# A change to a kernel

A Trainium2 kernel in raw Bass. Each change is traced through the code before it is run; then its result is given, and at the end why.

## The inputs

The reference program's inputs, by name, type and shape:

~~~text
x: float32 [6250, 256]
src: int32 [200000]
dst: int32 [200000]
edge_weight: float32 [200000]
L0_gnn_weight: float32 [256, 256]
L0_gnn_bias: float32 [256]
L0_mix_Wq: float32 [256, 256]
L0_mix_bq: float32 [256]
L0_mix_Wk: float32 [256, 256]
L0_mix_bk: float32 [256]
L0_mix_Wv: float32 [256, 256]
L0_mix_bv: float32 [256]
L0_mix_Wo: float32 [256, 256]
L0_mix_bo: float32 [256]
L0_mix_W1: float32 [256, 1024]
L0_mix_b1: float32 [1024]
L0_mix_W2: float32 [1024, 256]
L0_mix_b2: float32 [256]
L0_mix_ln1_g: float32 [256]
L0_mix_ln1_b: float32 [256]
L0_mix_ln2_g: float32 [256]
L0_mix_ln2_b: float32 [256]
L0_ffn_gamma: float32 [256]
L0_ffn_beta: float32 [256]
L0_ffn_Wr: float32 [256, 8]
L0_ffn_br: float32 [8]
L0_ffn_W1: float32 [8, 256, 512]
L0_ffn_b1: float32 [8, 512]
L0_ffn_W2: float32 [8, 512, 256]
L0_ffn_b2: float32 [8, 256]
~~~

## The kernel

This version passes the check below. Parts that the changes do not touch are left out, as marked.

~~~python
import concourse.bass as bass
from concourse import mybir
from contextlib import ExitStack
F32 = mybir.dt.float32
BF16 = mybir.dt.bfloat16
F16 = mybir.dt.float16
F32R = mybir.dt.float32r
I32 = mybir.dt.int32
I16 = mybir.dt.int16
U32 = mybir.dt.uint32
ALU = mybir.AluOpType
ACT = mybir.ActivationFunctionType
AX = mybir.AxisListType.X
ds = bass.ds
P = 128
# ... lines 16 to 20 left out
DH = D // NH
# ... lines 22 to 27 left out
NB = -(-N // P)
# ... lines 29 to 35 left out
CH = 8
STREAMS = 2
BATCH = JT * CH
NQ = -(-(EDGE_COLS + 1) // BATCH)
# ... lines 40 to 44 left out
RUN = 16
# ... lines 46 to 50 left out
assert (JT * P + NB * (RUN - 1)) // RUN <= KP
# ... lines 52 to 54 left out
ROOM = STREAMS * (RUN - 1)
HALF = 8
UNITS = HALF // 2
NG = (NE + NB * (ROOM + P - 1)) // P
STEPS_G = -(-NG // HALF)
NG = STEPS_G * HALF
# ... lines 61 to 69 left out
NSLOT = NG * P
assert NG % NPART == 0 and NG // NPART <= 512
ZERO_DMAS = 14
assert NSLOT * RECW % (P * ZERO_DMAS) == 0
ZW0 = NSLOT * RECW // (P * ZERO_DMAS)
DUMP = 2048
assert KP * RUN <= DUMP
# ... lines 77 to 103 left out
def wait(eng, sem, value, passed=None):
# ... lines 105 to 108 left out
class Chain:
    def __init__(self, eng, sem, passed=None):
        self.eng, self.sem, self.base, self.off, self.k, self.passed = eng, sem, 0, 0, 0, passed
    def __call__(self, ins, apart=False):
        self.k += 1
        ins.then_inc(self.sem, 1)
        (wait_apart if apart else wait)(self.eng, self.sem, self.off + (self.base + self.k), self.passed)
# ... lines 116 to 118 left out
    def turn(self, i, per):
        self.base, self.off, self.k = self.base + self.k, i * per, 0
    def end_turn(self, per):
        assert self.k == per, (self.k, per)
    def after(self, turns, per):
        self.base, self.off, self.k = self.base + turns * per, 0, 0
def over_turns(eng, chain, first, last, per, body):
    if chain is not None:
        chain.turn(0, 0)
    with eng.Fori(first, last) as i:
        if chain is not None:
            chain.off, chain.k = i * per - first * per, 0
        body(i)
        if chain is not None:
            chain.end_turn(per)
    if chain is not None:
        chain.after(last - first, per)
def over_sort(eng, chain, per, body):
    half = KEPT // 2
    body(0, GB, GB, 2)
    over_turns(eng, chain, 1, half - 1, per, lambda i: body(i, GB, GB, 2))
    body(half - 1, GB, GB, 1)
    over_turns(eng, chain, half, FULL - 1, per, lambda i: body(i, GB, GB, 0))
# ... lines 142 to 148 stand in the diff
    support = nc.dram_tensor("support", (NB * P, D), F32).ap()
    slots = nc.dram_tensor("slots", (NSLOT + STREAMS * DUMP, RECW), BF16).ap()
    xnb = nc.dram_tensor("xnb", (NB * P, D), F32).ap()
    resid = nc.dram_tensor("resid", (NB * P, D), F32).ap()
    routed = nc.dram_tensor("routed", (E * CAP + PT, ZW), F32).ap()
    ctx = ExitStack()
    with ctx:
        def sem(name):
            return ctx.enter_context(nc.semaphore(name))
        def alloc(stack, name, shape, dt=F32):
            return stack.enter_context(nc.sbuf_tensor(name, shape, dt))
        ident = alloc(ctx, "ident", [P, P])
        iota_row = alloc(ctx, "iota_row", [P, P])
        ones = alloc(ctx, "ones", [P, P])
        eps_col = alloc(ctx, "eps_col", [P, 1])
        b1_cols = alloc(ctx, "b1_cols", [P, E, HC])
        ps = [ctx.enter_context(nc.psum_tensor(f"ps{i}", [P, 512], F32)) for i in range(8)]
        early = ExitStack()
        wg_sb = alloc(early, "wg_sb", [P, KC, D])
# ... lines 168 to 171 left out
        w2_sb = alloc(early, "w2_sb", [P, FC, D])
        bkv_b = alloc(early, "bkv_b", [P, 2 * D])
        row_b = alloc(early, "row_b", [P, 7, D])
        bq_col = alloc(early, "bq_col", [P, KC])
        b1_col = alloc(early, "b1_col", [P, FC])
        blockones = alloc(early, "blockones", [P, P])
        mv = alloc(early, "mv", [P, NB, 2])
        rstd = alloc(early, "rstd", [P, NB])
        kvbd = alloc(early, "kvbd", [P, KC, P])
        ksum = alloc(early, "ksum", [P, KC])
        ksel = alloc(early, "ksel", [P, KC, P])
        stats = alloc(early, "stats", [P, GB, 6])
        gmv = alloc(early, "gmv", [P, GB, 2])
        grs = alloc(early, "grs", [P, GB])
        fmv = alloc(early, "fmv", [P, GB, 2])
        frs = alloc(early, "frs", [P, GB])
        gspan = alloc(early, "gspan", [P, 2, NB])
        gcol = alloc(early, "gcol", [P, 1])
        sorting = ExitStack()
# ... lines 191 to 196 stand in the diff
        before = alloc(sorting, "before", [P, JT, JT, CH], BF16)
        fresh = alloc(sorting, "fresh", [P, CH, NB + 1])
        k16 = alloc(sorting, "k16", [P, 2])
        zeros = alloc(sorting, "zeros", [P, 800], BF16)
        bkt = alloc(sorting, "bkt", [P, ECP], BF16)
        fields = alloc(sorting, "fields", [P, NQ * JT, NF, CH], BF16)
        raw = ExitStack()
        ea = alloc(raw, "ea", [P, ECP])
        eb = alloc(raw, "eb", [P, ECP])
        ec = alloc(raw, "ec", [P, ECP])
        ed = alloc(raw, "ed", [P, ECP])
        raw.close()
        marks = alloc(sorting, "marks", [P, JT, MROWS, CH], F16)
        piece = alloc(sorting, "piece", [P, JT, KP, CH], BF16)
        spread = alloc(sorting, "spread", [P, JT, RUN, NF, CH], BF16)
        onehot = [alloc(sorting, f"onehot{k}", [P, JT, NB, CH], BF16) for k in range(2)]
        place = alloc(sorting, "place", [P, JT, RUN, CH], BF16)
        same = alloc(sorting, "same", [P, JT, JT, CH], BF16)
        rec = [alloc(sorting, f"rec{k}", [P, CH, RUN, RECW], BF16) for k in range(2)]
        st_pos = [alloc(sorting, f"st_pos{k}", [P, CH], I32) for k in range(2)]
        tot = alloc(sorting, "tot", [P, STREAMS, NB])
# ... lines 218 to 224 stand in the diff
        reach = alloc(sorting, "reach", [P, CH, NB + 1])
        top_shift = alloc(sorting, "top_shift", [P, CH])
        rank = alloc(sorting, "rank", [P, NB, CH], F16)
        pos_i = alloc(sorting, "pos_i", [P, BATCH], I32)
        low_i = alloc(sorting, "low_i", [P, BATCH], I32)
        low_b = alloc(sorting, "low_b", [P, BATCH], BF16)
        high_b = alloc(sorting, "high_b", [P, BATCH], BF16)
        xin = alloc(sorting, "xin", [P, GB, D])
        xn1 = alloc(sorting, "xn1", [P, GB, D])
        xnT1 = alloc(sorting, "xnT1", [P, KC, GB * P])
        shift1 = alloc(sorting, "shift1", [P, GB])
        sup_sb = alloc(sorting, "sup_sb", [P, GB, D])
        tally = alloc(sorting, "tally", [P, NQ * CH, NB], F16)
        flags = alloc(sorting, "flags", [P, KEPT, JT * NB * CH], BF16)
        blank = alloc(sorting, "blank", [P, ZW0 // RECW, RECW], BF16)
        sorting.close()
        dest_i = alloc(early, "dest_i", [P, NG], I32)
        raws = [alloc(early, f"raws{a}", [P, WT, RECW], BF16) for a in range(2)]
        t_bits = alloc(early, "t_bits", [P, 3, WT], I32)
        t_dst = [alloc(early, f"t_dst{a}", [P, WT], I32) for a in range(2)]
# ... lines 245 to 269 left out
        R = alloc(early, "R", [P, NB + 1, D])
# ... lines 271 to 277 left out
        tok_all = alloc(late, "tok_all", [P, NB], I32)
# ... lines 279 to 294 left out
        run = alloc(late, "run", [P, GB + 1, E])
# ... lines 296 to 298 left out
        pos_r = [alloc(late, f"pos_r{r}", [P, TOPK, GB], I32) for r in range(ZB)]
        tail_f = alloc(late, "tail_f", [P, E])
        tail_i = alloc(late, "tail_i", [P, E], I32)
        filled_i = alloc(late, "filled_i", [P, E], I32)
# ... lines 303 to 310 left out
        expert_i = alloc(late, "expert_i", [P, NPAIR], I32)
        row_i = alloc(late, "row_i", [P, NPAIR], I32)
# ... lines 313 to 338 left out
        z_ready = sem("z_ready")
        oh_done = sem("oh_done")
        oh_read = sem("oh_read")
        tot_done = sem("tot_done")
        gspan_done = sem("gspan_done")
        gcol_done = sem("gcol_done")
        idx_done = sem("idx_done")
        t1v_done = sem("t1v_done")
        op_done = sem("op_done")
        sorted_ = sem("sorted")
        rec_done = sem("rec_done")
        var_done = sem("var_done")
        std_done = sem("std_done")
        xn_done = sem("xn_done")
        tr_done = sem("tr_done")
        trc_done = sem("trc_done")
        kv_done = sem("kv_done")
        kraw_done = sem("kraw_done")
        v_read = sem("v_read")
# ... lines 358 to 363 stand in the diff
        sup_done = sem("sup_done")
        sup_read = sem("sup_read")
        sup_stored = sem("sup_stored")
        kvacc_done = sem("kvacc_done")
        kvbd_done = sem("kvbd_done")
        iota_done = sem("iota_done")
        flags_done = sem("flags_done")
        flags_summed = sem("flags_summed")
        dest_done = sem("dest_done")
        xa_in = sem("xa_in")
        xf_in = sem("xf_in")
        conv_done = sem("conv_done")
        is_low_done = sem("is_low_done")
        hot_done = sem("hot_done")
        kxn_done = sem("kxn_done")
        ktr_done = sem("ktr_done")
        ktrc_done = sem("ktrc_done")
        scale_done = sem("scale_done")
        summed = sem("summed")
# ... lines 383 to 450 left out
        SCAT_ALL = NQ * CH // STREAMS * 16
# ... lines 452 to 454 left out
        def flagged(q, k, kept):
            if kept:
                return flags[:, ds(q, 1), :].rearrange("p a (j b c) -> p (a j) b c", b=NB, c=CH)
# ... lines 458 to 470 left out
        def _(sp):
            split = P * EDGE_COLS
            sp.wait_ge(e_ready, 1)
            for buf, a in ((eb[:, :].bitcast(I32), src), (ea[:, :].bitcast(I32), dst), (ec[:, :], edge_weight)):
# ... lines 475 to 477 left out
            def load_x(to, g, nb, done):
                if nb == GB:
                    sp.dma_start(to[:, :, :], x[ds(g * (GB * P), GB * P), :].rearrange("(t p) d -> p t d", p=P)).then_inc(done, 16)
# ... lines 481 to 486 left out
            for n, a in enumerate((bo, b2, ln1_g, ln1_b, ln2_g, ln2_b, gnn_b)):
# ... lines 488 to 501 left out
            sp.dma_start(R[:, :, :].rearrange("p a d -> p (a d)").bitcast(BF16).rearrange("p (a w) -> p a w", w=800),
                         zeros[:, None, :].to_broadcast([P, (NB + 1) * D // 400, 800])).then_inc(r_zero, 16)
            for s in range(STREAMS):
                sp.wait_ge(scattered[s], SCAT_ALL)
            sp.wait_ge(sup_stored, STORES)
            table = slots[0:NSLOT, :].rearrange("(g p) c -> p g c", p=P)
# ... lines 508 to 524 left out
            def load_expert(e):
                for n, (w, chunks) in enumerate(((eW1, KC), (eW2, HC))):
                    sp.dma_start(w_all[:, e, n, :].rearrange("p (c n) -> p c n", c=chunks),
                                 w[e, :, :].rearrange("(c p) n -> p c n", p=P)).then_inc(weights_in, 16)
            def first_tail_loads():
# ... lines 530 to 536 left out
                for k, a in enumerate((gamma, beta)):
# ... lines 538 to 599 left out
            def load_pair(i):
# ... lines 601 to 610 left out
                sp.dma_start(zt[i % RING][:, :, :], routed[ds(row, PT), :].rearrange("(t p) c -> p t c", p=P)).then_inc(zt_in[i % RING], 16)
            for i in range(AHEAD):
                load_pair(i)
            for i in range(NPAIR):
                k, j = i // STEP, i % STEP
                if i + AHEAD < NPAIR:
                    load_pair(i + AHEAD)
                if i == 1:
                    store_v(LEAD)
                    load_xb(LEAD + 2)
                    load_y(LEAD + 2)
                if k + LEAD < FULL and j == 2:
                    store_v(k + LEAD + 1)
                    load_xb(k + LEAD + 3)
                    load_y(k + LEAD + 3)
            sp.wait_ge(y_added, 32 * NPAIR)
        @block.gpsimd
        def _(pool):
            seq = Chain(pool, pool_seq)
# ... lines 630 to 635 stand in the diff
                      [[1, ZW0 // RECW]], base=0, channel_multiplier=0).then_inc(z_ready, 1)
# ... lines 637 to 642 stand in the diff
            pool.iota(k16[:, 0:1], [[0, 1]], base=0, channel_multiplier=1, allow_small_or_imprecise_dtypes=True)
            pool.iota(iota_b[:, :, :], [[1, NB], [0, CH]], base=0, channel_multiplier=0,
                      allow_small_or_imprecise_dtypes=True).then_inc(consts, 1)
            pool.affine_select(out=ident[:, :], in_=ones[:, :], compare_op=ALU.is_equal, fill=0.0, base=0,
                               pattern=[[-1, P]], channel_multiplier=1)
            pool.iota(iota_k[:, :, :], [[RUN, KP], [0, CH]], base=0, channel_multiplier=0, allow_small_or_imprecise_dtypes=True)
            pool.iota(iota_r[:, :, :], [[1, RUN], [0, CH]], base=0, channel_multiplier=0, allow_small_or_imprecise_dtypes=True)
            pool.memset(before[:, :, :, :], 0.0)
            seq(pool.memset(fresh[:, :, :], 1.0))
            for j in range(1, JT):
                pool.memset(before[:, j, 0:j, :], 1.0)
# ... lines 654 to 661 stand in the diff
            pool.affine_select(out=bv3, in_=bv3, compare_op=ALU.is_ge, fill=0.0, base=DH - 1,
                               pattern=[[DH, P // DH], [0, DH]], channel_multiplier=-1).then_inc(consts, 1)
            pool.wait_ge(slots_zero, 16 * ZERO_DMAS)
            def scatter(q, k):
                wait_apart(pool, idx_done, q + 1, pool_passed)
                for c in range(CH):
                    s = c % STREAMS
                    if c % (CH // 2) == 0:
                        wait_apart(pool, rec_done, q * 2 + (c // (CH // 2) + 1), pool_passed)
                    if c >= STREAMS or not (isinstance(q, int) and q == 0):
                        wait_apart(pool, scattered[s], q * (16 * CH // STREAMS) + 16 * (c // STREAMS), pool_passed)
                    pool.indirect_dma_start(
                        out=slots, out_offset=bass.IndirectOffsetOnAxis(ap=st_pos[k][0:KP, c:c + 1], axis=0),
                        in_=rec[k][0:KP, c, :, :].rearrange("p r f -> p (r f)"), in_offset=None).then_inc(scattered[s], 16)
            def pair(i, nb, nxt, kept):
                for k in range(2):
                    scatter(i * 2 + k, k)
            over_sort(pool, None, 0, pair)
            for s in range(STREAMS):
# ... lines 681 to 683 left out
            pool.iota(iota_x[:, :, :], [[1, P], [0, HALF]], base=0, channel_multiplier=0, allow_small_or_imprecise_dtypes=True)
            pool.iota(iota_g, [[1, NG]], base=0, channel_multiplier=0, allow_small_or_imprecise_dtypes=True).then_inc(iota_done, 1)
# ... lines 686 to 698 left out
            pool.affine_select(out=tri_l[:, :], in_=ones[:, :], compare_op=ALU.is_gt, fill=0.0, base=0,
                               pattern=[[1, P]], channel_multiplier=-1)
            for t in range(2):
                pool.iota(empty[:, t, TOK:TOK + 1].bitcast(I32), [[0, 1]], base=NB * P + t, channel_multiplier=2)
            pool.iota(tok_all[:, :], [[P, NB]], base=0, channel_multiplier=1)
            pool.iota(part_col[:, :], [[0, 1]], base=0, channel_multiplier=2, allow_small_or_imprecise_dtypes=True)
            seq(pool.iota(first_row[:, :], [[CAP, E]], base=0, channel_multiplier=0, allow_small_or_imprecise_dtypes=True))
            pool.sem_inc(const_l, 1)
            pool.dma_start(routed[E * CAP:E * CAP + PT, :].rearrange("(t p) c -> p t c", p=P), empty[:, :, :]).then_inc(empty_in, 16)
            def send(g, first, last):
                pool.wait_ge(place_done, g + 1)
                for n in range(first, min(last, TOPK * blocks(g))):
# ... lines 711 to 714 left out
            def send_tails(first, last):
                pool.wait_ge(tail_done, 1)
                for e in range(first, last):
# ... lines 718 to 720 left out
            def add_pair(i):
# ... lines 722 to 729 left out
                for t in range(2):
                    pool.indirect_dma_start(
                        out=out, out_offset=bass.IndirectOffsetOnAxis(ap=zt[i % RING][:, t, TOK:TOK + 1].bitcast(I32), axis=0),
# ... lines 733 to 752 left out
        def _(pe):
# ... lines 754 to 756 left out
            pe.matmul(counts, lhsT=zeros[:, 0:P], rhs=zeros[:, 0:NB * CH], start=True, stop=False)
            def flat(q, k, j, kept):
                return flagged(q, k, kept)[:, j, :, :].rearrange("p b c -> p (b c)")
            def sum_tally(q):
                pe.wait_ge(tallied, q + 1)
                pe.matmul(counts, lhsT=ident_h[:, :], rhs=tally[:, ds(q * CH, CH), :].rearrange("p c b -> p (c b)"),
                          start=False, stop=False, skip_group_check=True)
            def add_counts(i, kept):
                for k in range(2):
                    pe.wait_ge(oh_done, i * 2 + (k + 1))
                    for j in range(JT):
                        last = pe.matmul(ps[k][:, 0:NB * CH], lhsT=ones_bf[:, :], rhs=flat(i * 2 + k, k, j, kept),
                                         start=(j == 0), stop=(j == JT - 1))
                    last.then_inc(oh_read, 1)
                    if k == 1 or not (isinstance(i, int) and i == 0):
                        sum_tally(i * 2 + (k - 1))
            add_counts(0, True)
            over_turns(pe, None, 1, KEPT // 2, 0, lambda i: add_counts(i, True))
            over_turns(pe, None, KEPT // 2, PAIRS, 0, lambda i: add_counts(i, False))
            sum_tally(NQ - 1)
            pe.matmul(counts, lhsT=zeros[:, 0:P], rhs=zeros[:, 0:NB * CH], start=False, stop=True).then_inc(tot_done, 1)
            pe.wait_ge(consts, 2)
            pe.wait_ge(gspan_done, 1)
            pe.matmul(ps[6][0:NB, 0:1], lhsT=gspan[:, 0, :], rhs=ident[:, 0:1], start=True, stop=True).then_inc(gcol_done, 1)
            def transposes(nb, source, banks, done):
                for c in range(KC):
# ... lines 783 to 793 stand in the diff
            def sort(q, k, halves=(0, 1)):
                if 0 in halves:
                    pe.wait_ge(op_done, q + 1)
                for c in range(halves[0] * (CH // 2), halves[-1] * (CH // 2) + CH // 2):
                    half, o = c // (CH // 2), c % (CH // 2) * (RUN * NF)
                    if o == 0 and not (isinstance(q, int) and q == 0):
                        pe.wait_ge(rec_done, q * 2 + (half - 1))
                    for j in range(JT):
                        last = pe.matmul(ps[2 + half][0:KP, o:o + RUN * NF], lhsT=piece[:, j, :, c], rhs=spread[:, j, :, :, c],
                                         start=(j == 0), stop=(j == JT - 1))
                    if c % (CH // 2) == CH // 2 - 1:
                        last.then_inc(sorted_, 1)
            def products(i, j):
                if j == 0:
                    pe.wait_ge(trc_done, i + 1)
                if j >= 2 or not (isinstance(i, int) and i == 0):
                    pe.wait_ge(sup_read, i * GB + (j - 1))
                for c in range(KC):
                    last = pe.matmul(ps[5 + j % 2][:, 0:D], lhsT=xnT1[:, c, j * P:(j + 1) * P], rhs=wg_sb[:, c, :],
                                     start=(c == 0), stop=(c == KC - 1))
                last.then_inc(sup_done, 1)
            def turn(i, nb):
                pe.wait_ge(xn_done, i + 1)
                if not (isinstance(i, int) and i == 0):
# ... lines 818 to 871 left out
            def accumulate(b):
                n = P if b < NB - 1 else LASTN
                pe.wait_ge(kphi_done, b + 1)
                for c in range(KC):
                    last = pe.matmul(ps[7][:, c * (P + 4):c * (P + 4) + P + 1], lhsT=kphi[0:n, b % 2, c * P:(c + 1) * P],
                                     rhs=vaug[0:n, b % 2, c, 0:P + 1], start=False, stop=False, skip_group_check=True)
# ... lines 878 to 1019 left out
            def down(i, e):
# ... lines 1021 to 1023 left out
                for t in range(2):
                    for f in range(HC):
                        last = pe.matmul(ps[3][:, t * D:(t + 1) * D], lhsT=h_t[q][:, f, t * P:(t + 1) * P],
                                         rhs=w_all[:, ds(e, 1), 1, f * D:(f + 1) * D].rearrange("p e n -> p (e n)"),
# ... lines 1028 to 1047 left out
        def _(act):
            act.wait_ge(z_ready, 2)
            for k in range(ZERO_DMAS):
                act.dma_start(slots[0:NSLOT, :].rearrange("(p a t) c -> a p (t c)", p=P, a=ZERO_DMAS)[k, :, :],
# ... lines 1052 to 1056 left out
            for q in range(NQ):
                act.wait_ge(oh_read, q + 1)
                act.activation(tally[:, q * CH:(q + 1) * CH, :], ps[q % 2][:, 0:NB * CH].rearrange("p (b c) -> p c b", c=CH),
# ... lines 1060 to 1069 left out
            def pack(q, k):
                for half in range(2):
                    act.wait_ge(sorted_, q * 2 + (half + 1))
                    if half == 0 and not (isinstance(q, int) and q < 2):
                        for s in range(STREAMS):
                            act.wait_ge(scattered[s], q * (16 * CH // STREAMS) - 16 * CH // STREAMS)
                    act.activation(rec[k][0:KP, half * (CH // 2):(half + 1) * (CH // 2), :, :],
                                   ps[2 + half][0:KP, 0:CH // 2 * RUN * NF].rearrange("p (c r f) -> p c r f", r=RUN, f=NF),
                                   ACT.Copy).then_inc(rec_done, 1)
            def count(q):
                if not (isinstance(q, int) and q == 0):
                    act.wait_ge(t1v_done, q)
                act.activation(nrun[:, :, 1:NB + 1], tally[:, ds(q * CH, CH), :], ACT.Copy,
                               bias=(RUN - 1) / (2.0 * RUN), scale=1.0 / RUN).then_inc(parted, 1)
                act.wait_ge(parted, q + 1)
                act.activation(nrun[:, :, 1:NB + 1], nrun[:, :, 1:NB + 1], ACT.Copy, bias=WHOLE).then_inc(counted, 1)
            def take(i, j, nb):
                act.wait_ge(sup_done, i * GB + (j + 1))
                if j == 0 and not (isinstance(i, int) and i == 0):
                    act.wait_ge(sup_stored, i * 16)
                act.activation(sup_sb[:, j, :], ps[5 + j % 2][:, 0:D], ACT.Copy).then_inc(sup_read, 1)
                if j == nb - 1:
                    act.wait_ge(sup_read, i * GB + nb)
                    act.dma_start(support[ds(i * (GB * P), nb * P), :].rearrange("(t p) d -> p t d", p=P),
# ... lines 1094 to 1097 left out
            def normalise(i, nb):
                act.wait_ge(scale_done, i + 1)
                if not (isinstance(i, int) and i == 0):
# ... lines 1101 to 1104 left out
            def pair(i, nb, nxt, kept):
                if not (isinstance(i, int) and i == 0):
# ... lines 1107 to 1219 left out
            def take_up(i):
# ... lines 1221 to 1226 left out
                act.activation(w1_sel[q][:, :], w_all[:, ds(e, 1), 0, :].rearrange("p e n -> p (e n)"), ACT.Copy).then_inc(w1_done, 1)
# ... lines 1228 to 1247 left out
        def _(dve):
            seq = Chain(dve, dve_seq, dve_passed)
            srci, dsti, shifted = [e[:, :].bitcast(I32) for e in (eb, ea, ed)]
# ... lines 1251 to 1255 left out
            weight = ec[:, :].bitcast(I32)
            seq(dve.tensor_scalar(out=shifted, in0=srci, scalar1=7, scalar2=None, op0=ALU.logical_shift_right))
            seq(dve.tensor_copy(out=bkt[:, :], in_=shifted))
            dve.tensor_scalar(out=srci, in0=srci, scalar1=P - 1, scalar2=None, op0=ALU.bitwise_and)
            dve.tensor_scalar(out=dsti, in0=dsti, scalar1=16, scalar2=MARK, op0=ALU.logical_shift_left, op1=ALU.bitwise_or)
            seq(dve.tensor_scalar(out=shifted, in0=weight, scalar1=6, scalar2=0x180, op0=ALU.logical_shift_right, op1=ALU.bitwise_and))
            seq(dve.tensor_tensor(out=dsti, in0=dsti, in1=srci, op=ALU.bitwise_or))
            dve.tensor_scalar(out=srci, in0=weight, scalar1=20, scalar2=0xE00, op0=ALU.logical_shift_right, op1=ALU.bitwise_and)
            seq(dve.tensor_tensor(out=dsti, in0=dsti, in1=shifted, op=ALU.bitwise_or))
            seq(dve.tensor_tensor(out=dsti, in0=dsti, in1=srci, op=ALU.bitwise_or))
            seq(dve.tensor_scalar(out=weight, in0=weight, scalar1=LOW_BITS, scalar2=MARK, op0=ALU.bitwise_and, op1=ALU.bitwise_or))
# ... lines 1267 to 1271 left out
            def flag(q, k, n, kept=False):
                if not kept:
                    dve.wait_ge(oh_read, n - 1)
                dve.tensor_tensor(out=flagged(q, k, kept),
                                  in0=bkt[:, ds(q * BATCH, BATCH)].rearrange("p (j c) -> p j c", c=CH)[:, :, None, :].to_broadcast([P, JT, NB, CH]),
                                  in1=iota_b[:, None, :, :].to_broadcast([P, JT, NB, CH]), op=ALU.is_equal).then_inc(oh_done, 1)
            over_turns(dve, None, 0, KEPT // 2, 0, lambda i: [flag(i * 2 + k, k, i * 2 + k, True) for k in range(2)])
            over_turns(dve, None, KEPT // 2, PAIRS, 0, lambda i: [flag(i * 2 + k, k, i * 2 + k) for k in range(2)])
            dve.wait_ge(tot_done, 1)
            seq(dve.tensor_reduce(out=tot[:, :, :], in_=ps[7][:, 0:NB * CH].rearrange("p (i s b) -> p s b i", i=CH // STREAMS, s=STREAMS),
                                  axis=AX, op=ALU.add))
            seq(dve.tensor_tensor(out=gcount[:, :], in0=tot[:, 0, :], in1=tot[:, 1, :], op=ALU.add))
            seq(dve.tensor_scalar(out=gint[:, :], in0=gcount[:, :], scalar1=float(ROOM + P - 1), scalar2=None, op0=ALU.add))
            seq(dve.tensor_scalar(out=gint[:, :], in0=gint[:, :], scalar1=P.bit_length() - 1, scalar2=None, op0=ALU.logical_shift_right))
            seq(dve.tensor_copy(out=gcount[:, :], in_=gint[:, :]))
            seq(dve.tensor_tensor_scan(out=gspan[:, 0, :], data0=ones[:, 0:NB], data1=gcount[:, :], initial=0.0,
                                       op0=ALU.mult, op1=ALU.add))
            dve.tensor_tensor(out=gspan[:, 1, :], in0=gspan[:, 0, :], in1=gcount[:, :], op=ALU.subtract).then_inc(gspan_done, 1)
            dve.wait_ge(gspan_done, 1)
            dve.wait_ge(consts, 2)
# ... lines 1292 to 1314 stand in the diff
            def name_places(q, k):
                if not (isinstance(q, int) and q < 2):
                    for s in range(STREAMS):
                        dve.wait_ge(scattered[s], q * (16 * CH // STREAMS) - 16 * CH // STREAMS)
                dve.tensor_scalar(out=st_pos[k][:, :], in0=top_shift[:, :], scalar1=k16[:, 1:2], scalar2=None,
                                  op0=ALU.add).then_inc(idx_done, 1)
            def position(q, k, kept):
                b3 = bkt[:, ds(q * BATCH, BATCH)].rearrange("p (j c) -> p j c", c=CH)
                dve.tensor_tensor(out=same[:, :, :, :], in0=b3[:, :, None, :].to_broadcast([P, JT, JT, CH]),
                                  in1=b3[:, None, :, :].to_broadcast([P, JT, JT, CH]), op=ALU.is_equal)
                dve.wait_ge(oh_read, q + (NQ + 1))
                dve.scalar_tensor_tensor(out=rank[:, :, :], in0=first[:, :, 0:NB].rearrange("p c b -> p b c"), scalar=float(RUN),
                                         in1=ps[1][:, 0:NB * CH].rearrange("p (b c) -> p b c", c=CH),
                                         op0=ALU.mult, op1=ALU.add).then_inc(t1v_done, 1)
                dve.wait_ge(t1v_done, q + 1)
                seq(dve.tensor_tensor(out=marks[:, :, 0:NB, :], in0=flagged(q, k, kept),
                                      in1=rank[:, None, :, :].to_broadcast([P, JT, NB, CH]), op=ALU.mult))
                seq(dve.tensor_tensor(out=marks[:, :, NB:MROWS, :], in0=same[:, :, :, :], in1=before[:, :, :, :], op=ALU.mult))
                for w in (28, 14, 7):
                    seq(dve.tensor_tensor(out=marks[:, :, 0:w, :], in0=marks[:, :, 0:w, :], in1=marks[:, :, w:2 * w, :], op=ALU.add))
# ... lines 1335 to 1337 left out
                seq(dve.tensor_scalar(out=low_i[:, :], in0=pos_i[:, :], scalar1=RUN - 1, scalar2=None, op0=ALU.bitwise_and))
                dve.tensor_tensor(out=high_b[:, :], in0=pos_i[:, :], in1=low_i[:, :], op=ALU.subtract)
                seq(dve.tensor_copy(out=low_b[:, :], in_=low_i[:, :]))
            def spread_out(q, k):
                if not (isinstance(q, int) and q == 0):
                    dve.wait_ge(sorted_, q * 2)
                low3, high3 = [a[:, :].rearrange("p (j c) -> p j c", c=CH)[:, :, None, :] for a in (low_b, high_b)]
                seq(dve.tensor_tensor(out=place[:, :, :, :], in0=low3.to_broadcast([P, JT, RUN, CH]),
                                      in1=iota_r[:, None, :, :].to_broadcast([P, JT, RUN, CH]), op=ALU.is_equal))
                dve.tensor_tensor(out=piece[:, :, :, :], in0=high3.to_broadcast([P, JT, KP, CH]),
                                  in1=iota_k[:, None, :, :].to_broadcast([P, JT, KP, CH]), op=ALU.is_equal)
                dve.tensor_tensor(out=spread[:, :, :, :, :].rearrange("p j r f c -> p (j r) f c"),
                                  in0=place[:, :, :, :].rearrange("p j r c -> p (j r) c")[:, :, None, :].to_broadcast([P, JT * RUN, NF, CH]),
                                  in1=fields[:, ds(q * JT, JT), :, :].rearrange("p j f c -> p j (f c)")[:, :, None, :].to_broadcast([P, JT, RUN, NF * CH]),
                                  op=ALU.mult).then_inc(op_done, 1)
# ... lines 1353 to 1359 left out
            def normalise(i, nb):
                dve.wait_ge(std_done, i + 1)
                seq(dve.reciprocal(out=frs[:, 0:nb], in_=frs[:, 0:nb]))
                dve.tensor_copy(out=mv[:, ds(i * GB, nb), :], in_=fmv[:, 0:nb, :])
                dve.tensor_copy(out=rstd[:, ds(i * GB, nb)], in_=frs[:, 0:nb])
                dve.scalar_tensor_tensor(out=shift1[:, 0:nb], in0=fmv[:, 0:nb, 0], scalar=-1.0, in1=frs[:, 0:nb],
                                         op0=ALU.mult, op1=ALU.mult).then_inc(scale_done, 1)
# ... lines 1367 to 1390 left out
            over_sort(dve, seq, SORT_SEQ, pair)
            def close_keys():
                dve.wait_ge(kvacc_done, 1)
                for c in range(KC):
                    o = c * (P + 4)
                    seq(dve.tensor_copy(out=ksum[:, c:c + 1], in_=ps[7][:, o + P:o + P + 1]))
                    seq(dve.scalar_tensor_tensor(out=kvbd[:, c, :], in0=bkv_b[:, D + c * P:D + (c + 1) * P], scalar=ksum[:, c:c + 1],
                                                 in1=ps[7][:, o:o + P], op0=ALU.mult, op1=ALU.add))
                    dve.tensor_tensor(out=kvbd[:, c, :], in0=kvbd[:, c, :], in1=blockones[:, :], op=ALU.mult)
                for c in range(KC):
                    last = dve.tensor_scalar(out=ksel[:, c, :], in0=blockones[:, :], scalar1=ksum[:, c:c + 1], scalar2=None, op0=ALU.mult)
# ... lines 1402 to 1404 left out
            def convert(w, lo=0, hi=WT):
                a, n = w % 2, min(hi, NG - w * WT)
                words = raws[a][:, :, :].rearrange("p t c -> p (t c)").bitcast(I32).rearrange("p (t c) -> p t c", c=2)
                w_word, word = words[:, lo:n, 0], words[:, lo:n, 1]
                bits = [t_bits[:, k, lo:n] for k in range(3)]
                weight = t_w[a][:, lo:n].bitcast(I32)
# ... lines 1411 to 1416 left out
                dve.tensor_scalar(out=t_dst[a][:, lo:n], in0=word, scalar1=16, scalar2=0x1FFF, op0=ALU.logical_shift_right,
                                  op1=ALU.bitwise_and).then_inc(dst_done, 1)
                dve.tensor_scalar(out=bits[0], in0=word, scalar1=P - 1, scalar2=None, op0=ALU.bitwise_and)
                dve.tensor_scalar(out=bits[1], in0=word, scalar1=6, scalar2=0x6000, op0=ALU.logical_shift_left, op1=ALU.bitwise_and)
                dve.tensor_scalar(out=bits[2], in0=word, scalar1=9, scalar2=29, op0=ALU.logical_shift_right, op1=ALU.logical_shift_left)
                seq(dve.tensor_scalar(out=weight, in0=w_word, scalar1=LOW_BITS, scalar2=None, op0=ALU.bitwise_and))
# ... lines 1423 to 1426 left out
            def select(s):
# ... lines 1428 to 1431 left out
                dve.tensor_tensor(out=is_low[h][:, :, :], in0=iota_x[:, :, :],
                                  in1=t_low[a][:, None, col:col + HALF].to_broadcast([P, P, HALF]), op=ALU.is_equal).then_inc(is_low_done, 1)
            def carry_on(s):
                _, where = nc.values_load_multi_w_load_instructions(dest_i[0:1, s * HALF:(s + 1) * HALF], [mybir.EngineType.DVE], min_val=0, max_val=NB)
                for q in range(UNITS):
                    for t in range(2):
                        g = s * HALF + q * 2 + t
                        there = R[:, ds(where[q * 2 + t], 1), :].rearrange("p a d -> p (a d)")
# ... lines 1440 to 1444 left out
            def widen_keys(g):
# ... lines 1446 to 1448 left out
                for j in range(blocks(g)):
                    b = g * GB + j
                    last = dve.tensor_scalar(out=xn[:, j, :], in0=xa[:, j, :], scalar1=mv[:, b, 0:1], scalar2=rstd[:, b:b + 1],
                                             op0=ALU.subtract, op1=ALU.mult)
# ... lines 1453 to 1462 left out
            def widen(n, nb):
# ... lines 1464 to 1466 left out
                for j in range(nb):
                    b = n * GB + j
                    last = dve.tensor_scalar(out=xn[:, j, :], in0=xa[:, j, :], scalar1=mv[:, b, 0:1], scalar2=rstd[:, b:b + 1],
                                             op0=ALU.subtract, op1=ALU.mult)
# ... lines 1471 to 1488 left out
            def weigh_heads(n, nb, step):
# ... lines 1490 to 1496 left out
                else:
                    seq(dve.reciprocal(out=attnT[:, 1, 0:T], in_=attnT[:, 1, 0:T]))
                    for hh in range(KC):
                        last = dve.tensor_tensor(out=attnT[:, hh, 0:T], in0=ps[6 + hh][:, 0:T], in1=attnT[:, hh, 0:T], op=ALU.mult)
                    last.then_inc(attn_done, 1)
            def add_halves(nb, to, base, banks):
                for q in range(-(-nb // 2)):
                    w = min(2, nb - 2 * q)
                    last = dve.tensor_tensor(out=to[:, 2 * q:2 * q + w, :], in0=base[:, 2 * q:2 * q + w, :],
                                             in1=ps[banks + q][:, 0:w * D].rearrange("p (t d) -> p t d", d=D), op=ALU.add)
                return last
            def layer_norm(n, nb, t, m, r, std_ready, rows_gb, to):
                dve.wait_ge(std_ready, n + 1)
                seq(dve.reciprocal(out=r[:, 0:nb], in_=r[:, 0:nb]))
                for j in range(nb):
                    last = dve.scalar_tensor_tensor(out=t[:, j, :], in0=t[:, j, :], scalar=m[:, j, 0:1], in1=row_b[:, rows_gb[0], :],
                                                    op0=ALU.subtract, op1=ALU.mult)
                seq(last)
                for j in range(nb):
                    last = dve.scalar_tensor_tensor(out=to[:, j, :], in0=t[:, j, :], scalar=r[:, j:j + 1], in1=row_b[:, rows_gb[1], :],
                                                    op0=ALU.mult, op1=ALU.add)
# ... lines 1518 to 1522 left out
            for s in range(STREAMS):
# ... lines 1524 to 1584 left out
            def read(g):
# ... lines 1586 to 1588 left out
                base = xb[g % 2]
                seq(dve.tensor_tensor(out=base[:, 0:nb, :], in0=R[:, g * GB:g * GB + nb, :], in1=base[:, 0:nb, :], op=ALU.add))
                dve.scalar_tensor_tensor(out=y[k][:, 0:nb, :], in0=base[:, 0:nb, :], scalar=0.0, in1=y[k][:, 0:nb, :],
                                         op0=ALU.max, op1=ALU.add).then_inc(v_done, 1)
            def spread_of(g):
# ... lines 1594 to 1601 left out
                dve.tensor_scalar(out=lrs[:, g % 2, 0:nb], in0=lmv[:, g % 2, 0:nb, 1], scalar1=1.0 + EPS, scalar2=EPS * EPS,
                                  op0=ALU.mult, op1=ALU.add).then_inc(var_t, 1)
            def norm(g):
# ... lines 1605 to 1610 left out
                for j in range(nb):
                    last = dve.scalar_tensor_tensor(out=z[:, j, 0:D], in0=y[g % 3][:, j, :], scalar=lmv[:, k, j, 0:1],
                                                    in1=lrow_b[:, 0, :], op0=ALU.subtract, op1=ALU.mult)
                seq(last)
                for j in range(nb):
                    last = dve.scalar_tensor_tensor(out=z[:, j, 0:D], in0=z[:, j, 0:D], scalar=lrs[:, k, j:j + 1],
                                                    in1=lrow_b[:, 1, :], op0=ALU.mult, op1=ALU.add)
# ... lines 1618 to 1630 left out
            def mark(n):
                nb = blocks(n)
                seq(dve.tensor_copy(out=topf[:, 0:nb, :], in_=topi[:, 0:nb, 0:TOPK]))
                for m in range(TOPK):
                    last = dve.tensor_tensor(out=chosen[:, m, 0:nb, :], in0=iota_row[:, None, 0:E].to_broadcast([P, nb, E]),
                                             in1=topf[:, 0:nb, m:m + 1].to_broadcast([P, nb, E]), op=ALU.is_equal)
# ... lines 1637 to 1639 left out
            def weigh_shares(n):
# ... lines 1641 to 1644 left out
                seq(dve.tensor_tensor(out=gw[:, 0:nb, 3], in0=gw[:, 0:nb, 1], in1=gw[:, 0:nb, 2], op=ALU.mult))
                for m in range(TOPK):
                    last = dve.tensor_tensor(out=share[:, m, 0:nb, :], in0=chosen[:, m, 0:nb, :],
                                             in1=gw[:, 0:nb, 2 + m:3 + m].to_broadcast([P, nb, E]), op=ALU.mult)
                seq(last)
                dve.tensor_tensor(out=z[:, 0:nb, D:D + E], in0=share[:, 0, 0:nb, :], in1=share[:, 1, 0:nb, :], op=ALU.add)
                dve.tensor_copy(out=z[:, 0:nb, TOK].bitcast(I32), in_=tok_all[:, n * GB:n * GB + nb])
            def settle(n):
# ... lines 1653 to 1659 left out
                for m in range(TOPK):
                    last = dve.tensor_tensor(out=pick[:, m, 0:nb, :], in0=chosen[:, m, 0:nb, :], in1=rowpos[:, 0:nb, :], op=ALU.mult)
# ... lines 1662 to 1664 left out
            def list_pairs(first, last):
                n, partial = last - first, last == NPAIR
                seq(dve.tensor_tensor(out=filled_i[:, :], in0=run[:, 0, :], in1=first_row[:, :], op=ALU.subtract))
                if partial:
                    seq(dve.tensor_scalar(out=filled_i[:, :], in0=filled_i[:, :], scalar1=float(PT - 1), scalar2=None, op0=ALU.add))
                seq(dve.tensor_scalar(out=filled_i[:, :], in0=filled_i[:, :], scalar1=PT.bit_length() - 1, scalar2=None,
                                      op0=ALU.logical_shift_right))
                seq(dve.tensor_tensor_scan(out=ends[:, :], data0=ones[:, 0:E], data1=filled_i[:, :], initial=0.0, op0=ALU.mult, op1=ALU.add))
                seq(dve.tensor_tensor(out=ends[:, :], in0=ends[:, :], in1=taken[:, :], op=ALU.subtract))
                dve.scalar_tensor_tensor(out=taken[:, :], in0=ends[:, :], scalar=float(STEP), in1=taken[:, :], op0=ALU.min, op1=ALU.add)
                seq(dve.tensor_tensor(out=start[:, :], in0=filled_i[:, :], in1=ends[:, :], op=ALU.subtract))
                seq(dve.scalar_tensor_tensor(out=start[:, :], in0=start[:, :], scalar=float(PT), in1=first_row[:, :], op0=ALU.mult, op1=ALU.add))
# ... lines 1677 to 1680 left out
                seq(dve.tensor_tensor(out=past[:, 0:n, :], in0=past[:, 0:n, :], in1=leap[:, None, :].to_broadcast([P, n, E]), op=ALU.mult))
# ... lines 1682 to 1684 left out
                dve.tensor_scalar(out=row_i[:, first:last], in0=hops[:, 0:n], scalar1=float(E * CAP), scalar2=None, op0=ALU.min)
                dve.tensor_scalar(out=expert_i[:, first:last], in0=count_e[:, 0:n], scalar1=float(E - 1), scalar2=None,
# ... lines 1687 to 1693 left out
            dve.tensor_scalar(out=step_row[:, :], in0=iota_row[:, 0:NPAIR - LAST], scalar1=float(PT), scalar2=None, op0=ALU.mult)
            dve.memset(taken[:, :], 0.0)
            dve.memset(leap[:, E - 1:E], float(E * CAP))
# ... lines 1697 to 1725 left out
            def choose(i):
# ... lines 1727 to 1732 left out
                dve.tensor_copy(out=b1_sel[q][:, :], in_=b1_cols[:, ds(e, 1), :].rearrange("p e f -> p (e f)")).then_inc(picked, 1)
                return e
            def weigh(i, e):
# ... lines 1736 to 1739 left out
                seq(dve.tensor_tensor(out=y_w[q][:, :, :], in0=ps[3][:, :].rearrange("p (t d) -> p t d", d=D),
                                      in1=b2_b[:, ds(e, 1), :].to_broadcast([P, 2, D]), op=ALU.add))
                for t in range(2):
                    last = dve.tensor_scalar(out=y_w[q][:, t, :], in0=y_w[q][:, t, :], scalar1=zt[i % RING][:, t, D:D + E][:, ds(e, 1)],
                                             scalar2=None, op0=ALU.mult)
# ... lines 1745 to 1793 left out
~~~

## The check

Each version is built for the chip and then run in the instruction-level simulator with its race detector on. The run must end, and the outputs must be finite and agree with the reference within bounds. A version can fail by a data race, a semaphore race, a deadlock, NaN or inf, wrong values, a read of memory that it has not written, or a refusal by the build. The simulator fills memory that was never written with NaN and refuses most reads of bytes that still belong to an earlier tile. The race detector takes semaphore waits and drains, with what follows from them, as order. Queue order serves between TensorE's matmuls and transposes, except in the row-tile case below; on another engine it does not order a compute instruction's write after an earlier compute instruction's read, whatever the distance. It also counts as data races, when nothing orders them, two engines on one PSUM bank and 32-partition quadrant, reads included; two matmuls from different row tiles of one tiling mode into one bank and quadrant; and two Pool instructions in which different Q7 cores both read or both write the same 16 partitions, the cores being counted from each operand's start partition. A wait on an engine's compute instruction covers its earlier compute instructions. Most reads of SBUF or PSUM bytes last written under another tensor's name are refused, padding included.

## Change 1, to the kernel above

~~~diff
--- before.py
+++ after.py
@@ -142,7 +142,8 @@
     body(FULL - 1, GB, 1, 0)
     body(FULL, 1, 0, 0)
     body(FULL + 1, 0, 0, 0)
-SORT_SEQ = 34
+SORT_SEQ = 28
+DIGIT = 2048
 WHOLE = float(1 << 23)
 def program(nc, x, src, dst, edge_weight, gnn_w, gnn_b, Wq, bq, Wk, bk, Wv, bv, Wo, bo,
             W1, b1, W2, b2, ln1_g, ln1_b, ln2_g, ln2_b, gamma, beta, Wr, br, eW1, eb1, eW2, eb2, out):
@@ -191,6 +192,7 @@
         tri_bf = alloc(sorting, "tri_bf", [P, P], BF16)
         ones_bf = alloc(sorting, "ones_bf", [P, P], BF16)
         ident_h = alloc(sorting, "ident_h", [P, P], F16)
+        digit_h = alloc(sorting, "digit_h", [P, P], F16)
         iota_b = alloc(sorting, "iota_b", [P, NB, CH], BF16)
         iota_k = alloc(sorting, "iota_k", [P, KP, CH], BF16)
         iota_r = alloc(sorting, "iota_r", [P, RUN, CH], BF16)
@@ -218,7 +220,9 @@
         gcount = alloc(sorting, "gcount", [P, NB])
         gint = alloc(sorting, "gint", [P, NB], I32)
         gbase = alloc(sorting, "gbase", [P, NB])
-        runs = alloc(sorting, "runs", [P, CH + STREAMS, NB + 1])
+        runs = alloc(sorting, "runs", [P, STREAMS, NB + 1])
+        runs_i = alloc(sorting, "runs_i", [P, 3, STREAMS, NB + 1], I32)
+        runs_h = alloc(sorting, "runs_h", [P, 2, STREAMS, NB + 1], F16)
         nrun = alloc(sorting, "nrun", [P, CH, NB + 1], F32)
         first = alloc(sorting, "first", [P, CH, NB + 1])
         shift = alloc(sorting, "shift", [P, CH, NB + 1])
@@ -358,6 +362,8 @@
         parted = sem("parted")
         counted = sem("counted")
         tallied = sem("tallied")
+        starts_done = sem("starts_done")
+        runs_done = sem("runs_done")
         kexp_done = sem("kexp_done")
         kphi_done = sem("kphi_done")
         acc_done = sem("acc_done")
@@ -630,6 +636,7 @@
             pool.memset(zeros[:, :], 0.0).then_inc(z_ready, 1)
             pool.memset(ones_bf[:, :], 1.0)
             seq(pool.memset(ident_h[:, :], 1.0))
+            seq(pool.memset(digit_h[:, :], float(DIGIT)))
             seq(pool.memset(ones[:, :], 1.0))
             seq(pool.memset(blank[:, :, :], 0.0))
             pool.iota(blank[:, :, :].rearrange("p t c -> p (t c)").bitcast(I16).rearrange("p (t c) -> p t c", c=RECW)[:, :, RECW - 1],
@@ -637,6 +644,8 @@
             pool.affine_select(out=tri_bf[:, :], in_=ones_bf[:, :], compare_op=ALU.is_gt, fill=0.0, base=0,
                                pattern=[[1, P]], channel_multiplier=-1)
             seq(pool.affine_select(out=ident_h[:, :], in_=ident_h[:, :], compare_op=ALU.is_equal, fill=0.0, base=0,
+                                   pattern=[[-1, P]], channel_multiplier=1))
+            seq(pool.affine_select(out=digit_h[:, :], in_=digit_h[:, :], compare_op=ALU.is_equal, fill=0.0, base=0,
                                    pattern=[[-1, P]], channel_multiplier=1))
             pool.iota(iota_row[:, :], [[1, P]], base=0, channel_multiplier=0, allow_small_or_imprecise_dtypes=True)
             pool.iota(k16[:, 1:2], [[0, 1]], base=0, channel_multiplier=RUN, allow_small_or_imprecise_dtypes=True)
@@ -654,8 +663,7 @@
             pool.memset(fresh[:, :, 0:1], 0.0)
             pool.memset(nrun[:, :, 0:1], 0.0)
             for s in range(STREAMS):
-                for c in range(s, CH + STREAMS, STREAMS):
-                    pool.memset(runs[:, c, NB:NB + 1], float(NSLOT + s * DUMP))
+                pool.memset(runs[:, s, NB:NB + 1], float(NSLOT + s * DUMP))
             bv3 = blockones[:, :].rearrange("p (h d) -> p h d", d=DH)
             seq(pool.affine_select(out=bv3, in_=ones[:, :].rearrange("p (h d) -> p h d", d=DH), compare_op=ALU.is_ge,
                                    fill=0.0, base=0, pattern=[[-DH, P // DH], [0, DH]], channel_multiplier=1))
@@ -783,11 +791,32 @@
                     for j in range(nb):
                         last = pe.transpose(ps[banks[c]][:, j * P:(j + 1) * P], source[:, j, c * P:(c + 1) * P], ident[:, :])
                 last.then_inc(done, 1)
+            begins = ps[0][:, 0:CH * (NB + 1)].rearrange("p (c b) -> p c b", b=NB + 1)
+            def first_runs():
+                pe.matmul(ps[0][:, 0:CH * (NB + 1)], lhsT=zeros[:, 0:P], rhs=zeros[:, 0:CH * (NB + 1)], start=True, stop=False)
+                pe.wait_ge(starts_done, 1)
+                for c in range(0, CH, STREAMS):
+                    for d, place_value in enumerate((ident_h, digit_h)):
+                        pe.matmul(begins[:, c:c + STREAMS, :], lhsT=place_value[:, :], rhs=runs_h[:, d, :, :],
+                                  start=False, stop=False, skip_group_check=True)
+                for c in range(STREAMS, CH, STREAMS):
+                    pe.matmul(begins[:, c:CH, 0:NB], lhsT=ident_h[:, :], rhs=tally[:, 0:CH - c, :],
+                                     start=False, stop=False, skip_group_check=True)
+                pe.matmul(ps[0][:, 0:CH * (NB + 1)], lhsT=zeros[:, 0:P], rhs=zeros[:, 0:CH * (NB + 1)],
+                          start=False, stop=True).then_inc(runs_done, 1)
+            def next_runs(q):
+                for c in range(0, CH, STREAMS):
+                    last = pe.matmul(begins[:, :, 0:NB], lhsT=ident_h[:, :], rhs=tally[:, ds(q * CH - (CH - c), CH), :],
+                                     start=False, stop=False, skip_group_check=True)
+                last.then_inc(runs_done, 1)
             def ranks(q, k, kept):
+                if isinstance(q, int) and q == 0:
+                    first_runs()
+                else:
+                    pe.wait_ge(t1v_done, q)
+                    next_runs(q)
                 if not kept:
                     pe.wait_ge(oh_done, q + (NQ + 1 - KEPT))
-                if not (isinstance(q, int) and q == 0):
-                    pe.wait_ge(t1v_done, q)
                 for j in range(JT):
                     last = pe.matmul(ps[1][:, 0:NB * CH], lhsT=tri_bf[:, :], rhs=flat(q, k, j, kept), start=(j == 0), stop=(j == JT - 1))
                 last.then_inc(oh_read, 1)
@@ -1292,23 +1321,25 @@
             seq(dve.tensor_scalar(out=runs[:, 0, 0:NB], in0=gspan[:, 1, :], scalar1=float(P), scalar2=None, op0=ALU.mult))
             seq(dve.scalar_tensor_tensor(out=runs[:, 1, 0:NB], in0=tot[:, 0, :], scalar=float(RUN - 1), in1=runs[:, 0, 0:NB],
                                          op0=ALU.add, op1=ALU.add))
+            seq(dve.tensor_copy(out=runs_i[:, 0, :, :], in_=runs[:, :, :]))
+            dve.tensor_scalar(out=runs_i[:, 1, :, :], in0=runs_i[:, 0, :, :], scalar1=DIGIT - 1, scalar2=None, op0=ALU.bitwise_and)
+            seq(dve.tensor_scalar(out=runs_i[:, 2, :, :], in0=runs_i[:, 0, :, :], scalar1=DIGIT.bit_length() - 1, scalar2=None,
+                                  op0=ALU.logical_shift_right))
+            dve.tensor_copy(out=runs_h[:, :, :, :], in_=runs_i[:, 1:3, :, :]).then_inc(starts_done, 1)
             dve.wait_ge(gcol_done, 1)
             dve.tensor_copy(out=gcol[0:NB, 0:1], in_=ps[6][0:NB, 0:1])
             def bcast3(a, shape):
                 return a.to_broadcast(shape)
             def locate(q):
-                cnt = tally[:, ds(q * CH, CH), :]
                 dve.wait_ge(counted, q + 1)
-                dve.tensor_tensor_scan(out=first[:, :, :].rearrange("p c b -> p (c b)"),
-                                       data0=fresh[:, :, :].rearrange("p c b -> p (c b)"),
-                                       data1=nrun[:, :, :].bitcast(I16).rearrange("p c (b h) -> p (c b) h", h=2)[:, :, 0],
-                                       initial=0.0, op0=ALU.mult, op1=ALU.add)
-                for c in range(0, CH, STREAMS):
-                    seq(dve.tensor_tensor(out=runs[:, c + STREAMS:c + 2 * STREAMS, 0:NB], in0=runs[:, c:c + STREAMS, 0:NB],
-                                          in1=cnt[:, c:c + STREAMS, :], op=ALU.add))
-                seq(dve.scalar_tensor_tensor(out=shift[:, :, :], in0=first[:, :, :], scalar=-float(RUN), in1=runs[:, 0:CH, :],
+                seq(dve.tensor_tensor_scan(out=first[:, :, :].rearrange("p c b -> p (c b)"),
+                                           data0=fresh[:, :, :].rearrange("p c b -> p (c b)"),
+                                           data1=nrun[:, :, :].bitcast(I16).rearrange("p c (b h) -> p (c b) h", h=2)[:, :, 0],
+                                           initial=0.0, op0=ALU.mult, op1=ALU.add))
+                dve.wait_ge(runs_done, q + 1)
+                seq(dve.scalar_tensor_tensor(out=shift[:, :, :], in0=first[:, :, :], scalar=-float(RUN),
+                                             in1=ps[0][:, 0:CH * (NB + 1)].rearrange("p (c b) -> p c b", b=NB + 1),
                                              op0=ALU.mult, op1=ALU.add))
-                dve.tensor_copy(out=runs[:, 0:STREAMS, 0:NB], in_=runs[:, CH:CH + STREAMS, 0:NB])
                 seq(dve.scalar_tensor_tensor(out=reach[:, :, :], in0=first[:, :, :], scalar=k16[:, 0:1], in1=shift[:, :, :],
                                              op0=ALU.is_le, op1=ALU.mult))
                 seq.later(dve.tensor_reduce(out=top_shift[:, :], in_=reach[:, :, :], axis=AX, op=ALU.max))
~~~

### Trace

1. Hunks in order.
- `SORT_SEQ` 34 to 28, new `DIGIT = 2048`: the per-turn count of `dve_seq`.
- New `digit_h` [P, P] F16 in `sorting`.
- `runs` shrinks to [P, STREAMS, NB+1]; new `runs_i` I32 and `runs_h` F16.
- New semaphores `starts_done`, `runs_done`.
- Pool: `seq` memset of `digit_h` to 2048, `seq` affine_select to a diagonal; the dump column of `runs` is written for two rows only.
- PE: `begins` in `ps[0]`, `first_runs`, `next_runs`; `ranks` calls them, and the `t1v_done` wait moves ahead.
- DVE: `runs` split into digits, `starts_done` raised; `locate` drops four `seq` adds and a copy, puts the scan under `seq`, waits on `runs_done`, reads `ps[0]`.

2. `SORT_SEQ`. `locate` loses CH/STREAMS = 4 `seq` calls and gains 1, a net of 3 fewer. The PE and Pool pairs handle two batches a turn (`scatter(i * 2 + k, k)`), so 2 × 3 = 6, and 34 − 6 = 28. The assert in `end_turn` agrees with this count, given two `locate` calls per pair; the DVE `pair` body is left out.

3. Digits. Does fp16 hold them? The low digit is at most 2047 and the multiplier 2048, both exact in fp16. The high digit is (NSLOT + DUMP) >> 11, exact up to 2048, which would need over four million slots. The product high × 2048 accumulates in fp32 PSUM. The bit ops are I32 to I32, like `low_i`. The tally was already F16 and fed to PE with `ident_h`, so the fp16 × fp16 pairing is legal. No rounding enters.

4. DVE digit chain. `runs_i[:, 0]` is written under `seq`. The `bitwise_and` into `[:, 1]` has no increment, but the following shift is under `seq`, and a wait on an engine's compute instruction covers its earlier compute instructions. The copy to `runs_h` therefore reads finished data. Column NB of `runs` comes from Pool memsets issued before the affine_select carrying `then_inc(consts, 1)`, and DVE has `dve.wait_ge(consts, 2)` before the copy. Every element of `runs`, `runs_i` and `runs_h` is written before it is read.

5. `digit_h`. Memset under `seq`, in-place select under `seq`, both ahead of the `consts` increments. PE has `pe.wait_ge(consts, 2)` before `first_runs`. Closed by that wait.

6. Is `ps[0]` free for `begins`? In the count phase PE writes `ps[k]` and ACT reads `ps[q % 2]` into `tally`. `sum_tally(q)` waits `tallied >= q + 1`, and `sum_tally(NQ - 1)` precedes the sort phase, so every ACT read of `ps[0]` is ordered before the `start=True` matmul. The line incrementing `tallied` is left out; its use as a wait places it on that activation. In the sort phase the printed users are `ps[1]` (ranks), `ps[2]`, `ps[3]` (sort), `ps[5]`, `ps[6]` (products). The `banks` given to `transposes` in `turn` are left out. With KC = 2 (two `ps[6 + hh]` banks, `ps[7]` as the last) the transposes need two banks. Banks 4 and 7 are unused in print in this phase, `counts` in `ps[7]` being finished after `tot_done`. Nothing printed puts a transpose in bank 0.

7. Bank size and bits. The marks folding 28, 14, 7 gives MROWS = 56 = NB + JT, so NB ≤ 55 and CH × (NB+1) ≤ 448 fp32, within 512 columns and within the 800 columns of `zeros`. The Trainium skill, PSUM — Partial Sum Buffer, states that a first matmul clears the bits of the bank and sets them on the columns it writes, and later ones add where set. The zero matmul covers all CH × (NB+1) columns on 128 partitions, so each later `start=False` matmul adds, the strided `0:NB` outputs included. Adding after `stop=True` works as well, since that flag has no effect on the bits, and `next_runs` passes `skip_group_check=True`. The page's warning about a second first-matmul in the same bank applies only if bank 0 is shared, step 6.

8. Values, batch 0. Old rule: start[c] = start[c−2] + tally[c−2]. New: each row pair gets base[s] from the digits. Shifts c = 2, 4, 6 add `tally[0:CH-c]` to rows c..7. Row 7 gets tally 5, 3, 1; row 2 gets tally 0; rows 0 and 1 get nothing. This matches the old recurrence. Column NB keeps NSLOT + s × DUMP on every row.

9. Values, batch q ≥ 1. Moving from q−1 to q, row r must gain tally rows q×8 + r − 8, −6, −4, −2. The slice starts at `q * CH - (CH - c)`, for c = 0, 2, 4, 6 that is q×8 − 8, −6, −4, −2. For q = 1, row 0 gains 0, 2, 4, 6; row 7 gains 7, 9, 11, 13, and with 1, 3, 5 this gives all odd rows below 15. For q = NQ−1 the highest row read is q×8 + 5, inside NQ × CH. All of `tally` is written before the sort phase. A register slice on the moving operand of `tally` is already used by `sum_tally`.

10. PE write after DVE read of `ps[0]`. `locate(q−1)` reads `ps[0]` under `seq`. `next_runs(q)` follows `pe.wait_ge(t1v_done, q)`. That increment comes from `position(q−1)`, which reads `first`, the product of `locate(q−1)`, so it comes later on DVE and covers the read. In the other direction `locate(q)` waits `runs_done >= q + 1`, on the last matmul; the Trainium skill, TensorE: Matmul & The Clock Gate, states that matmuls complete in program order. Increment q+1 needs `t1v_done >= q`, which follows the DVE wait for value q, so the semaphore has one meaning per wait.

11. Deadlock? `locate(q)` now needs PE to have entered `ranks(q)`. That needs `t1v_done >= q` from `position(q−1)`. If DVE ran `locate(q)` before `position(q−1)` it would hang, but `locate(q)` overwrites the single `first` buffer that `position(q−1)` reads, and already waits on `counted`, which ACT raises only after `t1v_done >= q`. So that order is fixed. The remaining risk is PE work queued before `ranks(q)` that waits on DVE work queued after `locate(q)`, such as `sort(q−1)` waiting on `op_done` from `spread_out(q−1)`. The pair bodies of PE and DVE are left out, so this is not shown. `runs_done` is raised before the `oh_done` wait in `ranks`, so a `flag` issued after `locate(q)` forms no cycle. For q = 0, `starts_done` is raised before any `locate`.

12. Removed code. The four adds carried the wait that covered the scan; the scan now has its own `seq` before `shift` reads `first`. The removed copy had no semaphore.

13. Space. `digit_h` adds 256 B. With NB+1 ≤ 56, `runs` loses 8 rows of 224 B, `runs_i` adds 6 such rows and `runs_h` 448 B. The net is near +256 B; the total cannot be formed.

14. Weighing. No fault follows from the printed lines. The riskiest new access is PE adding into `ps[0]` in `next_runs` against the DVE read in `locate`, closed by `pe.wait_ge(t1v_done, q)` and `dve.wait_ge(runs_done, q + 1)`. The open points are the unseen transpose banks and the unseen pair order, which could give a race or a hang. The forecast is a pass.

Verdict before the run: it passes the check (chance of passing: 70 in 100).

### Result

The version passed the check. It also gave the right result on a Trainium2 chip.

## Why change 1 passed

A near version failed with a data race:

~~~text
RaceCondition: Single-core race (core 0)
WRITE(slots) without proper synchronization with prior op WRITE(slots) that updates scattered0 to 32, but this WRITE only waited on scattered0 >= 16. Both are SDMA packets (numbered per (queue, engine) ring, over the whole run, in the order their producers registered them): prior is packet #2 on SWDGE queue 0 (qPoolDynamic) engine 0; current is packet #3 on SWDGE queue 0 (qPoolDynamic) engine 0: same ring (engine 0), but no packet from #2 up to (not including) #3 carries DMB or WB, and a bit on the later packet itself orders nothing before it. Remedy: DMB or WB on the earlier packet (or one be [cut]
[cut]
~~~

From that version to this one:

~~~diff
--- before.py
+++ after.py
@@ -794,13 +794,15 @@
             begins = ps[0][:, 0:CH * (NB + 1)].rearrange("p (c b) -> p c b", b=NB + 1)
             def first_runs():
+                pe.matmul(ps[0][:, 0:CH * (NB + 1)], lhsT=zeros[:, 0:P], rhs=zeros[:, 0:CH * (NB + 1)], start=True, stop=False)
                 pe.wait_ge(starts_done, 1)
                 for c in range(0, CH, STREAMS):
                     for d, place_value in enumerate((ident_h, digit_h)):
                         pe.matmul(begins[:, c:c + STREAMS, :], lhsT=place_value[:, :], rhs=runs_h[:, d, :, :],
-                                  start=(d == 0), stop=False, skip_group_check=True)
+                                  start=False, stop=False, skip_group_check=True)
                 for c in range(STREAMS, CH, STREAMS):
-                    last = pe.matmul(begins[:, c:CH, 0:NB], lhsT=ident_h[:, :], rhs=tally[:, 0:CH - c, :],
+                    pe.matmul(begins[:, c:CH, 0:NB], lhsT=ident_h[:, :], rhs=tally[:, 0:CH - c, :],
                                      start=False, stop=False, skip_group_check=True)
-                last.then_inc(runs_done, 1)
+                pe.matmul(ps[0][:, 0:CH * (NB + 1)], lhsT=zeros[:, 0:P], rhs=zeros[:, 0:CH * (NB + 1)],
+                          start=False, stop=True).then_inc(runs_done, 1)
             def next_runs(q):
                 for c in range(0, CH, STREAMS):
~~~

The fragile place is the accumulator `begins` in `ps[0]`. The Trainium skill, PSUM — Partial Sum Buffer, gives the rule: a first matmul clears the written-bits of the whole bank on the quadrants it writes, and a later matmul adds where a bit is set and overwrites where it is clear. This version has one `start=True`, the zero matmul over `0:CH * (NB + 1)`, which sets every bit, so all later matmuls add.

The near version used `start=(d == 0)` for c = 0, 2, 4, 6. Each start cleared the bits of the earlier row pairs, so only rows 6 and 7 kept theirs. The shift for c = 2 then overwrote columns `0:NB` of rows 2 to 5 with `tally` rows 0 to 3, dropping the bases from `runs_h`.

Besides `idx_done` and `rec_done`, each scatter waits only on `scattered[s]` of its own stream, so it is not ordered after the latest scatter of the other stream. The two streams are safe only because their bases are disjoint, stream 1 starting `tot[:, 0, :]` plus `RUN - 1` beyond stream 0. The message names c = 2 of batch 0, the scatter that takes `scattered0` to 32, and c = 3, the only later scatter issued while Pool has waited for no more than `scattered0 >= 16`; c = 4 waits for 32. Both had lost their bases and overlapped in `slots`. The near version on a chip: not run.

The trace in hindsight. Step 7 decided it: the zero matmul covers every column, so each `start=False` matmul adds; steps 8 and 9 confirmed the sums. The trace did not note that the unordered scatters of the two streams depend on these values, which is where the near version broke. Step 2 assumed two `locate` calls per pair, step 6 rested on the unprinted `tallied` increment, transpose `banks` and a guessed KC, step 7 on an inferred bound for NB, steps 10 and 11 on the unprinted pair order. The pass settles the `SORT_SEQ` count, the sharing of bank 0, the hang and the space doubt.

To carry over. When several matmul groups build a running sum in one PSUM bank and quadrant, check that no further `start=True` is issued there while a sum is still to be added to and that every column later added to has its bit set. If that sum becomes scatter offsets, check whether scatters with no wait between them rely on it to stay disjoint.
